# DLRM tower: first lookup table loaded and split in two parts, transposes and gram units rescheduled, and the last two tiles' MLP layers interleaved with new PSUM homes

A Trainium2 kernel in raw Bass, reviewed for correctness before it was run.

## The reference

~~~python
import numpy as np
import jax
import jax.numpy as jnp
def _softmax(x, axis=-1):
    return jax.nn.softmax(x, axis=axis)
def _gelu(x):
    return jax.nn.gelu(x, approximate=True)
def _silu(x):
    return jax.nn.silu(x)
def _sigmoid(x):
    return jax.nn.sigmoid(x)
def _layernorm(x, axis=-1, eps=1e-05):
    m = jnp.mean(x, axis=axis, keepdims=True)
    v = jnp.var(x, axis=axis, keepdims=True)
    return (x - m) / jnp.sqrt(v + eps)
def _scatter_add(tgt, idx, src, axis=0):
    return tgt.at[idx].add(src)
def _segment_sum(src, seg, n):
    return jax.ops.segment_sum(src, seg, n)
kernel_name = 'mk_dlrm_tower_d1_rec_r8_cc8c44'
def setup_inputs(seed: int=0):
    np.random.seed(seed)
    _w = jnp.asarray
    def _rec_inputs():
        import jax
        import jax.numpy as jnp
        _tk = jax.random.key(seed)
        dense_ctx = jax.random.normal(jax.random.fold_in(_tk, 190), (512, 16), jnp.float32)
        ids = jnp.stack([jax.random.randint(jax.random.fold_in(_tk, 200 + f), (512,), 0, v, jnp.int32) for f, v in enumerate([125000, 12500, 12500, 1250, 1000, 1250, 1000, 1000, 1000, 1250, 1250, 1000, 1000, 1250, 1250, 1000, 1250, 12500, 1250, 1250, 1000, 1000, 1250, 12500, 12500, 12500, 12500])], axis=1)
        tbl_0 = 0.05 * jax.random.normal(jax.random.fold_in(_tk, 500 + 0), (125000, 128), jnp.float32)
        tbl_1 = 0.05 * jax.random.normal(jax.random.fold_in(_tk, 500 + 1), (12500, 128), jnp.float32)
        tbl_2 = 0.05 * jax.random.normal(jax.random.fold_in(_tk, 500 + 2), (12500, 128), jnp.float32)
        tbl_3 = 0.05 * jax.random.normal(jax.random.fold_in(_tk, 500 + 3), (1250, 128), jnp.float32)
        tbl_4 = 0.05 * jax.random.normal(jax.random.fold_in(_tk, 500 + 4), (1000, 128), jnp.float32)
        tbl_5 = 0.05 * jax.random.normal(jax.random.fold_in(_tk, 500 + 5), (1250, 128), jnp.float32)
        tbl_6 = 0.05 * jax.random.normal(jax.random.fold_in(_tk, 500 + 6), (1000, 128), jnp.float32)
        tbl_7 = 0.05 * jax.random.normal(jax.random.fold_in(_tk, 500 + 7), (1000, 128), jnp.float32)
        tbl_8 = 0.05 * jax.random.normal(jax.random.fold_in(_tk, 500 + 8), (1000, 128), jnp.float32)
        tbl_9 = 0.05 * jax.random.normal(jax.random.fold_in(_tk, 500 + 9), (1250, 128), jnp.float32)
        tbl_10 = 0.05 * jax.random.normal(jax.random.fold_in(_tk, 500 + 10), (1250, 128), jnp.float32)
        tbl_11 = 0.05 * jax.random.normal(jax.random.fold_in(_tk, 500 + 11), (1000, 128), jnp.float32)
        tbl_12 = 0.05 * jax.random.normal(jax.random.fold_in(_tk, 500 + 12), (1000, 128), jnp.float32)
        tbl_13 = 0.05 * jax.random.normal(jax.random.fold_in(_tk, 500 + 13), (1250, 128), jnp.float32)
        tbl_14 = 0.05 * jax.random.normal(jax.random.fold_in(_tk, 500 + 14), (1250, 128), jnp.float32)
        tbl_15 = 0.05 * jax.random.normal(jax.random.fold_in(_tk, 500 + 15), (1000, 128), jnp.float32)
        tbl_16 = 0.05 * jax.random.normal(jax.random.fold_in(_tk, 500 + 16), (1250, 128), jnp.float32)
        tbl_17 = 0.05 * jax.random.normal(jax.random.fold_in(_tk, 500 + 17), (12500, 128), jnp.float32)
        tbl_18 = 0.05 * jax.random.normal(jax.random.fold_in(_tk, 500 + 18), (1250, 128), jnp.float32)
        tbl_19 = 0.05 * jax.random.normal(jax.random.fold_in(_tk, 500 + 19), (1250, 128), jnp.float32)
        tbl_20 = 0.05 * jax.random.normal(jax.random.fold_in(_tk, 500 + 20), (1000, 128), jnp.float32)
        tbl_21 = 0.05 * jax.random.normal(jax.random.fold_in(_tk, 500 + 21), (1000, 128), jnp.float32)
        tbl_22 = 0.05 * jax.random.normal(jax.random.fold_in(_tk, 500 + 22), (1250, 128), jnp.float32)
        tbl_23 = 0.05 * jax.random.normal(jax.random.fold_in(_tk, 500 + 23), (12500, 128), jnp.float32)
        tbl_24 = 0.05 * jax.random.normal(jax.random.fold_in(_tk, 500 + 24), (12500, 128), jnp.float32)
        tbl_25 = 0.05 * jax.random.normal(jax.random.fold_in(_tk, 500 + 25), (12500, 128), jnp.float32)
        tbl_26 = 0.05 * jax.random.normal(jax.random.fold_in(_tk, 500 + 26), (12500, 128), jnp.float32)
        _rk = jax.random.fold_in(_tk, 7)
        W_top1 = 0.0521996 * jax.random.normal(jax.random.fold_in(_tk, 801), (367, 512), jnp.float32)
        W_top2 = 0.0441942 * jax.random.normal(jax.random.fold_in(_tk, 802), (512, 256), jnp.float32)
        W_top3 = 0.0625 * jax.random.normal(jax.random.fold_in(_tk, 803), (256, 1), jnp.float32)
        b_top1 = jnp.zeros((512,), jnp.float32)
        b_top2 = jnp.zeros((256,), jnp.float32)
        return (dense_ctx, ids, tbl_0, tbl_1, tbl_2, tbl_3, tbl_4, tbl_5, tbl_6, tbl_7, tbl_8, tbl_9, tbl_10, tbl_11, tbl_12, tbl_13, tbl_14, tbl_15, tbl_16, tbl_17, tbl_18, tbl_19, tbl_20, tbl_21, tbl_22, tbl_23, tbl_24, tbl_25, tbl_26, W_top1, b_top1, W_top2, b_top2, W_top3)
    dense_ctx, ids, tbl_0, tbl_1, tbl_2, tbl_3, tbl_4, tbl_5, tbl_6, tbl_7, tbl_8, tbl_9, tbl_10, tbl_11, tbl_12, tbl_13, tbl_14, tbl_15, tbl_16, tbl_17, tbl_18, tbl_19, tbl_20, tbl_21, tbl_22, tbl_23, tbl_24, tbl_25, tbl_26, W_top1, b_top1, W_top2, b_top2, W_top3 = _rec_inputs()
    def _L0_rec_setup():
        import jax, jax.numpy as jnp
        import numpy as np
        def _tri_indices(num_feas):
            return np.array([i * num_feas + j for j in range(1, num_feas) for i in range(j)], dtype=np.int32)
        key = jax.random.key(seed)
        batch, num_feas, embed_dim = (2048, 27, 128)
        inputs = jax.random.normal(key, (batch, num_feas, embed_dim), dtype=jnp.float32)
        return {'inputs': inputs, 'num_feas': num_feas}
    _L0_rec_all = _L0_rec_setup()
    _L0_rec_in = {k: v for k, v in _L0_rec_all.items() if k in ()}
    del _L0_rec_all
    return {'dense_ctx': dense_ctx, 'ids': ids, 'tbl_0': tbl_0, 'tbl_1': tbl_1, 'tbl_2': tbl_2, 'tbl_3': tbl_3, 'tbl_4': tbl_4, 'tbl_5': tbl_5, 'tbl_6': tbl_6, 'tbl_7': tbl_7, 'tbl_8': tbl_8, 'tbl_9': tbl_9, 'tbl_10': tbl_10, 'tbl_11': tbl_11, 'tbl_12': tbl_12, 'tbl_13': tbl_13, 'tbl_14': tbl_14, 'tbl_15': tbl_15, 'tbl_16': tbl_16, 'tbl_17': tbl_17, 'tbl_18': tbl_18, 'tbl_19': tbl_19, 'tbl_20': tbl_20, 'tbl_21': tbl_21, 'tbl_22': tbl_22, 'tbl_23': tbl_23, 'tbl_24': tbl_24, 'tbl_25': tbl_25, 'tbl_26': tbl_26, 'W_top1': W_top1, 'b_top1': b_top1, 'W_top2': W_top2, 'b_top2': b_top2, 'W_top3': W_top3}
def reference(dense_ctx, ids, tbl_0, tbl_1, tbl_2, tbl_3, tbl_4, tbl_5, tbl_6, tbl_7, tbl_8, tbl_9, tbl_10, tbl_11, tbl_12, tbl_13, tbl_14, tbl_15, tbl_16, tbl_17, tbl_18, tbl_19, tbl_20, tbl_21, tbl_22, tbl_23, tbl_24, tbl_25, tbl_26, W_top1, b_top1, W_top2, b_top2, W_top3):
    import jax
    import jax.numpy as jnp
    def _L0_rec_ref(inputs, num_feas):
        import jax, jax.numpy as jnp
        import numpy as np
        def _tri_indices(num_feas):
            return np.array([i * num_feas + j for j in range(1, num_feas) for i in range(j)], dtype=np.int32)
        dot = jnp.einsum('bnd,bmd->bnm', inputs, inputs)
        idx = jnp.asarray(_tri_indices(num_feas))
        flat = dot.reshape(inputs.shape[0], num_feas * num_feas)
        return flat[:, idx]
    e = jnp.stack([tbl_0[ids[:, 0]], tbl_1[ids[:, 1]], tbl_2[ids[:, 2]], tbl_3[ids[:, 3]], tbl_4[ids[:, 4]], tbl_5[ids[:, 5]], tbl_6[ids[:, 6]], tbl_7[ids[:, 7]], tbl_8[ids[:, 8]], tbl_9[ids[:, 9]], tbl_10[ids[:, 10]], tbl_11[ids[:, 11]], tbl_12[ids[:, 12]], tbl_13[ids[:, 13]], tbl_14[ids[:, 14]], tbl_15[ids[:, 15]], tbl_16[ids[:, 16]], tbl_17[ids[:, 17]], tbl_18[ids[:, 18]], tbl_19[ids[:, 19]], tbl_20[ids[:, 20]], tbl_21[ids[:, 21]], tbl_22[ids[:, 22]], tbl_23[ids[:, 23]], tbl_24[ids[:, 24]], tbl_25[ids[:, 25]], tbl_26[ids[:, 26]]], axis=1)
    z = _L0_rec_ref(e, 27)
    z = z.reshape(z.shape[0], -1)
    h = jnp.concatenate([z, dense_ctx], axis=1)
    h = jnp.maximum(h @ W_top1 + b_top1, 0.0)
    h = jnp.maximum(h @ W_top2 + b_top2, 0.0)
    y = h @ W_top3
    return y
_drawn_inputs = setup_inputs
def setup_inputs(seed=0):
    import zlib
    import numpy as np
    out = dict(_drawn_inputs(seed))
    spreads = {'b_top1': (0.0, 0.1), 'b_top2': (0.0, 0.1)}
    factors = {}
    for name, (base, spread) in spreads.items():
        noise = np.random.default_rng([zlib.crc32(name.encode()), seed]).standard_normal(out[name].shape)
        drawn = base * np.exp(spread * noise) if base else spread * noise
        out[name] = jnp.asarray(drawn.astype(out[name].dtype))
    for name, factor in factors.items():
        out[name] = (out[name] * factor).astype(out[name].dtype)
    return out
~~~

## The kernel before

This version passed the check below.

~~~python
from contextlib import ExitStack
import concourse.bass as bass
from concourse import mybir
F32 = mybir.dt.float32
F32R = mybir.dt.float32r
I32 = mybir.dt.int32
ALU = mybir.AluOpType
ACT = mybir.ActivationFunctionType
P = 128
QUAD = 32
QUADS = P // QUAD
LOOKED_UP = [4, 6, 7, 8, 11, 12, 15, 20, 21]
ROWS_K = 125
def runs(features):
    out = []
    for n, f in enumerate(features):
        if out and out[-1][1] + out[-1][2] == f:
            out[-1][2] += 1
        else:
            out.append([n, f, 1])
    return out
def build_tower(nc, ids, ids_by_feature, dense_ctx_t, tables, W1, b1, W2, b2, W3, out):
    batch, FEATS = ids.shape
    D = tables[0].shape[1]
    TILES = batch // P
    CTX = dense_ctx_t.shape[0]
    H1, H2 = W2.shape
    H1C, H2C = H1 // P, H2 // P
    SLOTS = (FEATS - 1 + 1) // QUADS + 1
    MOVED_SLOTS = 3
    K_SLOTS = SLOTS - MOVED_SLOTS
    SHORT = QUADS * MOVED_SLOTS - 2
    GAP = QUAD - SHORT
    assert QUADS * 2 * MOVED_SLOTS - 2 <= GAP
    FIRST_SLOT = [1, 1, 0, 0]
    CTX_ROWS = CTX // 2
    assert CTX_ROWS <= SHORT
    gathered_features = [f for f in range(FEATS) if f not in LOOKED_UP]
    FGROUPS = [gathered_features[n:n + 4] for n in range(0, len(gathered_features), 4)]
    NFG = len(FGROUPS)
    NK = len(LOOKED_UP)
    CH = tables[LOOKED_UP[0]].shape[0] // ROWS_K
    SPRAY = 120
    RING = 3
    WARM = 12
    DVE_CH = CH - 1
    SG = QUADS
    UNITG = 8
    UNITS = P // (SG * UNITG)
    WIDTH = SG * (FEATS - 1)
    ROWS = QUAD * (SG - 1) + FEATS - 1
    with ExitStack() as ctx:
        def sb(name, shape, dt=F32):
            return ctx.enter_context(nc.sbuf_tensor(name, shape, dt))
        def pb(name, shape):
            return ctx.enter_context(nc.psum_tensor(name, shape, F32))
        def sem(name):
            return ctx.enter_context(nc.semaphore(name))
        ids_sb = sb("ids_sb", [P, TILES, FEATS], I32)
        emb = sb("emb", [P, TILES, sum(map(len, FGROUPS)), D])
        embT = sb("embT", [P, TILES, P, QUAD])
        table = sb("table", [P, RING, CH, D])
        idrow = sb("idrow", [P, RING, batch], I32)
        idrel = sb("idrel", [P, 2, batch])
        hi = sb("hi", [P, 2, CH, D], F32R)
        lo = sb("lo", [P, 2, CH, D], F32R)
        onehot = sb("onehot", [P, 2, CH, batch], F32R)
        base_i = sb("base_i", [P, 1], I32)
        base_f = sb("base_f", [P, 1])
        pairs = sb("pairs", [P, 2, SLOTS, P])
        w1_sb = sb("w1_sb", [P, K_SLOTS, H1])
        w2_sb = sb("w2_sb", [P, H1C, H2])
        w3_sb = sb("w3_sb", [P, H2C])
        b1_sb = sb("b1_sb", [P, H1C])
        b2_sb = sb("b2_sb", [P, H2C])
        h1T = sb("h1T", [P, H1C, P])
        h2T = sb("h2T", [P, H2C, P])
        y_sb = sb("y_sb", [P, TILES])
        ident = sb("ident", [P, P])
        warm = sb("warm", [P, 1])
        chunk = sb("chunk", [P, 1])
        near = sb("near", [P, batch])
        tr_ps = pb("tr_ps", [P, 2, 4, P])
        gram_ps = pb("gram_ps", [P, 2, UNITG, P])
        acc = pb("acc", [P, 2, 4 * P])
        ids_loaded = sem("ids_loaded")
        table_loaded = [sem(f"table_loaded{r}") for r in range(RING)]
        gathered = [sem(f"gathered{g}") for g in range(NFG)]
        w1_zeroed = sem("w1_zeroed")
        pads_zeroed = sem("pads_zeroed")
        ident_zero = sem("ident_zero")
        ident_ready = sem("ident_ready")
        base_i_ready = sem("base_i_ready")
        base_f_ready = sem("base_f_ready")
        idrel_ready = sem("idrel_ready")
        near_ready = sem("near_ready")
        chunk_ready = sem("chunk_ready")
        weights_loaded = sem("weights_loaded")
        w1_loaded = sem("w1_loaded")
        onehot_by_dve = sem("onehot_by_dve")
        onehot_by_act = sem("onehot_by_act")
        hi_ready = sem("hi_ready")
        lo_ready = sem("lo_ready")
        looked_up = sem("looked_up")
        vectors_out = sem("vectors_out")
        transposed = sem("transposed")
        embT_by = [sem("embT_by_dve"), sem("embT_by_act")]
        gram_done = sem("gram_done")
        pairs_by_dve = sem("pairs_by_dve")
        pairs_by_act = sem("pairs_by_act")
        rows_moved = [sem("rows_moved0"), sem("rows_moved1")]
        pairs_zeroed = sem("pairs_zeroed")
        ctx_loaded = sem("ctx_loaded")
        h1_done = sem("h1_done")
        relu1_by_act = sem("relu1_by_act")
        relu1_by_dve = sem("relu1_by_dve")
        h2_done = sem("h2_done")
        relu2_by_act = sem("relu2_by_act")
        relu2_by_dve = sem("relu2_by_dve")
        y_done = sem("y_done")
        y_copied = sem("y_copied")
        stored = sem("stored")
        def tr(t, groups):
            return [("transposes", t, g) for g in groups] if t < TILES else []
        STEPS = tr(1, range(NK - 1 - NFG, NFG - 1)) + [("gram", 0, 0), ("gram", 0, 1)]
        STEPS += tr(1, [NFG - 1]) + [("gram", 0, 2), ("gram", 0, 3)]
        for t in range(1, TILES - 1):
            STEPS += [("gram", t, 0), ("gram", t, 1)] + tr(t + 1, [0]) + [("gram", t, 2), ("h1", t - 1, None)]
            STEPS += tr(t + 1, [1]) + [("h2", t - 1, None)] + tr(t + 1, [2]) + [("y", t - 1, None)]
            STEPS += tr(t + 1, range(3, NFG)) + [("gram", t, 3)]
        t = TILES - 1
        STEPS += [("gram", t, u) for u in range(UNITS)]
        STEPS += [("h1", t - 1, None), ("h2", t - 1, None), ("h1", t, None), ("y", t - 1, None),
                  ("h2", t, None), ("y", t, None)]
        MOVES = QUADS
        IN_LOOKUPS = [(0, g) for g in range(NFG)] + [(1, g) for g in range(NK - 1 - NFG)]
        def tr_index(t, g):
            return t * NFG + g
        def h1_ps(t, n):
            if t < TILES - 1:
                return acc[:, n // 2, P * (n % 2):P * (n % 2 + 1)]
            return acc[:, n, 0:P] if n < 2 else gram_ps[:, 1, 4 * (n - 2), :]
        def h2_ps(t, m):
            return acc[:, m, 2 * P:3 * P] if t < TILES - 2 else gram_ps[:, 0, 4 * m, :]
        def y_ps(t):
            return acc[:, 0, 3 * P + t:3 * P + t + 1] if t < TILES - 2 else tr_ps[:, 0, 0, t:t + 1]
        def h1_read(t, n):
            return H1C * t + (n + 1 if t == TILES - 1 else 2 * (n // 2 + 1))
        block = ctx.enter_context(nc.Block())
        @block.sync
        def _(sp):
            def load_table(k):
                f, r = LOOKED_UP[k], k % RING
                if k >= RING:
                    sp.wait_ge(lo_ready, k - RING + 1)
                src = tables[f].rearrange("(k c) d -> k c d", c=CH)
                sp.dma_start(idrow[0:ROWS_K, r, :],
                             ids_by_feature[f].partition_broadcast(ROWS_K)).then_inc(table_loaded[r], 16)
                sp.dma_start(table[0:SPRAY, r, :, :], src[0:SPRAY, :, :]).then_inc(table_loaded[r], 16)
                sp.dma_start(table[SPRAY:ROWS_K, r, :, :], src[SPRAY:, :, :]).then_inc(table_loaded[r], 16)
            sp.dma_start(ids_sb[:, :, :], ids.rearrange("(p t) f -> p t f", t=TILES)).then_inc(ids_loaded, 16)
            for k in range(RING):
                load_table(k)
            def load_context(t):
                for q in range(2):
                    sp.dma_start(pairs[QUAD * q:QUAD * q + CTX_ROWS, t % 2, 0, :],
                                 dense_ctx_t[CTX_ROWS * q:CTX_ROWS * (q + 1), t, :]).then_inc(ctx_loaded, 16)
            sp.dma_start(b1_sb[:, :], b1).then_inc(weights_loaded, 16)
            sp.dma_start(b2_sb[:, :], b2).then_inc(weights_loaded, 16)
            sp.dma_start(w3_sb[:, :], W3).then_inc(weights_loaded, 16)
            for k in range(RING, NK):
                load_table(k)
            sp.wait_ge(w1_zeroed, 1)
            row = 0
            for j in range(1, FEATS):
                a, q = divmod(j + 1, QUADS)
                at = QUAD * q + (GAP if a < MOVED_SLOTS else 0)
                sp.dma_start(w1_sb[at:at + j, a if a < MOVED_SLOTS else a - MOVED_SLOTS, :],
                             W1[row:row + j, :]).then_inc(w1_loaded, 16)
                row += j
            for q in range(2):
                sp.dma_start(w1_sb[QUAD * q + GAP:QUAD * q + GAP + CTX_ROWS, 0, :],
                             W1[row:row + CTX_ROWS, :]).then_inc(w1_loaded, 16)
                row += CTX_ROWS
            sp.dma_start(w2_sb[:, :, :], W2.rearrange("(c k) n -> k c n", k=P)).then_inc(weights_loaded, 16)
            sp.wait_ge(pairs_zeroed, 1)
            load_context(0)
            load_context(1)
            for t in range(TILES):
                sp.wait_ge(pairs_by_dve, UNITS * (t + 1))
                sp.wait_ge(pairs_by_act, UNITS * (t + 1))
                sp.wait_ge(ctx_loaded, 16 * 2 * min(t + 2, TILES))
                for q in range(QUADS):
                    sp.dma_start(pairs[QUAD * q + GAP:QUAD * (q + 1), t % 2, MOVED_SLOTS:2 * MOVED_SLOTS, :],
                                 pairs[QUAD * q:QUAD * q + SHORT, t % 2, 0:MOVED_SLOTS, :]).then_inc(rows_moved[t % 2], 16)
                if t + 2 < TILES:
                    sp.wait_ge(rows_moved[t % 2], 16 * MOVES * (t // 2 + 1))
                    load_context(t + 2)
            sp.wait_ge(y_copied, 2)
            sp.dma_start(out.rearrange("(p t) o -> p (t o)", t=TILES), y_sb[:, :]).then_inc(stored, 16)
            sp.wait_ge(stored, 16)
        @block.gpsimd
        def _(pool):
            nc.gpsimd.iota(base_i[:, :], pattern=[[0, 1]], base=0, channel_multiplier=-CH).then_inc(base_i_ready, 1)
            nc.gpsimd.memset(ident[:, :], 0.0).then_inc(ident_zero, 1)
            pool.wait_ge(ident_zero, 1)
            nc.gpsimd.affine_select(out=ident[:, :], in_=ident[:, :], compare_op=ALU.not_equal, fill=1.0,
                                    base=0, pattern=[[-1, P]], channel_multiplier=1).then_inc(ident_ready, 1)
            nc.gpsimd.memset(w1_sb[:, :, :], 0.0).then_inc(w1_zeroed, 1)
            pool.wait_ge(ids_loaded, 16)
            for t in range(TILES):
                n = 0
                for g, group in enumerate(FGROUPS):
                    if t > 0:
                        pool.wait_ge(gathered[g], 16 * len(group) * t)
                    for f in group:
                        pool.indirect_dma_start(emb[:, t, n, :], None, tables[f],
                                                bass.IndirectOffsetOnAxis(ids_sb[:, t, f:f + 1], 0),
                                                ).then_inc(gathered[g], 16)
                        n += 1
        @block.tensor
        def _(pe):
            def transposes(t, g):
                n = tr_index(t, g)
                pe.wait_ge(gathered[g], 16 * len(FGROUPS[g]) * (t + 1))
                if n >= 2:
                    pe.wait_ge(embT_by[n % 2], n // 2)
                first = sum(map(len, FGROUPS[:g]))
                for k in range(len(FGROUPS[g])):
                    last = nc.tensor.transpose(tr_ps[:, n % 2, k, :], emb[:, t, first + k, :], ident[:, :])
                last.then_inc(transposed, 1)
            def look_up(k):
                b = k % 2
                pe.wait_ge(hi_ready, k + 1)
                if k >= 2:
                    pe.wait_ge(vectors_out, k - 1)
                for c in range(CH):
                    if c < DVE_CH:
                        pe.wait_ge(onehot_by_dve, DVE_CH * k + c + 1)
                    else:
                        pe.wait_ge(onehot_by_act, k + 1)
                    nc.tensor.matmul(acc[:, b, :], hi[0:ROWS_K, b, c, :], onehot[0:ROWS_K, b, c, :],
                                     start=(c == 0), stop=False)
                pe.wait_ge(lo_ready, k + 1)
                for c in range(CH):
                    last = nc.tensor.matmul(acc[:, b, :], lo[0:ROWS_K, b, c, :], onehot[0:ROWS_K, b, c, :],
                                            start=False, stop=(c == CH - 1))
                last.then_inc(looked_up, 1)
            def gram(t, n):
                if t == 0 and n == 0:
                    pe.wait_ge(vectors_out, NK)
                    pe.wait_ge(pads_zeroed, 1)
                if n == 0:
                    groups = tr_index(t + 1, 0)
                    pe.wait_ge(embT_by[0], -(-groups // 2))
                    pe.wait_ge(embT_by[1], groups // 2)
                u = UNITS * t + n
                if u >= 2:
                    pe.wait_ge(pairs_by_dve, u - 1)
                    pe.wait_ge(pairs_by_act, u - 1)
                vectors = embT[:, t, :, :].rearrange("d p f -> d (p f)")
                for g in range(UNITG):
                    p0 = SG * (UNITG * n + g)
                    last = nc.tensor.matmul(gram_ps[0:ROWS, u % 2, g, 0:WIDTH], vectors[:, QUAD * p0:QUAD * p0 + ROWS],
                                            embT[:, t, p0:p0 + SG, 1:FEATS], start=True, stop=True)
                last.then_inc(gram_done, 1)
            def h1(t):
                pe.wait_ge(pairs_by_dve, UNITS * (t + 1))
                pe.wait_ge(pairs_by_act, UNITS * (t + 1))
                pe.wait_ge(w1_loaded, 16 * (FEATS + 1))
                pe.wait_ge(rows_moved[t % 2], 16 * MOVES * (t // 2 + 1))
                for n in range(H1C):
                    for a in range(K_SLOTS):
                        last = nc.tensor.matmul(h1_ps(t, n),
                                                w1_sb[:, a, P * n:P * (n + 1)], pairs[:, t % 2, a + MOVED_SLOTS, :],
                                                start=(a == 0), stop=(a == K_SLOTS - 1))
                    last.then_inc(h1_done, 1)
            def h2(t):
                pe.wait_ge(weights_loaded, 16 * 4)
                if t >= TILES - 2:
                    pe.wait_ge(pairs_by_dve, UNITS * TILES)
                    pe.wait_ge(pairs_by_act, UNITS * TILES)
                for c in range(H1C):
                    if t < TILES - 2 and c == 0:
                        pe.wait_ge(relu1_by_act, 2 * t + 2)
                        pe.wait_ge(relu1_by_dve, 2 * t + 2)
                    elif t >= TILES - 2:
                        pe.wait_ge(relu1_by_act if c < 2 else relu1_by_dve, 2 * t + c % 2 + 1)
                    for m in range(H2C):
                        last = nc.tensor.matmul(h2_ps(t, m), w2_sb[:, c, P * m:P * (m + 1)], h1T[:, c, :],
                                                start=(c == 0), stop=(c == H1C - 1))
                        if c == H1C - 1:
                            last.then_inc(h2_done, 1)
            def y(t):
                for m in range(H2C):
                    pe.wait_ge((relu2_by_act, relu2_by_dve)[m], t + 1)
                    last = nc.tensor.matmul(y_ps(t), h2T[:, m, :], w3_sb[:, m:m + 1],
                                            start=(m == 0), stop=(m == H2C - 1))
                last.then_inc(y_done, 1)
            pe.wait_ge(ident_ready, 1)
            for _ in range(WARM):
                nc.tensor.matmul(tr_ps[:, 1, 0, :], ident[:, :], ident[:, :], start=True, stop=True)
            for k in range(NK):
                if k >= 1:
                    transposes(*IN_LOOKUPS[k - 1])
                look_up(k)
            for kind, t, arg in STEPS:
                if kind == "transposes":
                    transposes(t, arg)
                elif kind == "gram":
                    gram(t, arg)
                elif kind == "h1":
                    h1(t)
                elif kind == "h2":
                    h2(t)
                else:
                    y(t)
        def move_pairs(copy, t, n, s):
            view = gram_ps[QUAD * s:QUAD * s + FEATS - 1, (UNITS * t + n) % 2, :, :]
            p0 = SG * UNITG * n
            for q in range(QUADS):
                a = FIRST_SLOT[q]
                col = (FEATS - 1) * s + QUADS * a + q - 2
                src = view[:, :, col:col + QUADS * (SLOTS - 1 - a) + 1:QUADS]
                dst = pairs[QUAD * q:QUAD * q + FEATS - 1, t % 2, a:SLOTS, p0 + s:p0 + SG * UNITG:SG]
                last = copy(dst.rearrange("r a g -> r g a"), src)
            return last
        def move_vectors(copy, t, g):
            for k, f, n in runs(FGROUPS[g]):
                last = copy(embT[:, t, :, f:f + n],
                            tr_ps[:, tr_index(t, g) % 2, k:k + n, :].rearrange("d f p -> d p f"))
            return last
        @block.vector
        def _(dve):
            def transposes(t, g):
                if tr_index(t, g) % 2 == 0:
                    dve.wait_ge(transposed, tr_index(t, g) + 1)
                    move_vectors(nc.vector.tensor_copy, t, g).then_inc(embT_by[0], 1)
            nc.vector.memset(chunk[:, :], -float(CH - 1)).then_inc(chunk_ready, 1)
            dve.wait_ge(base_i_ready, 1)
            nc.vector.tensor_copy(base_f[:, :], base_i[:, :]).then_inc(base_f_ready, 1)
            nc.vector.memset(pairs[:, :, 0, :], 0.0)
            nc.vector.memset(pairs[:, :, SLOTS - 1, :], 0.0).then_inc(pairs_zeroed, 1)
            nc.vector.memset(embT[:, :, :, FEATS:QUAD], 0.0).then_inc(pads_zeroed, 1)
            for k in range(NK):
                r, b = k % RING, k % 2
                dve.wait_ge(idrel_ready, k + 1)
                if k >= 2:
                    dve.wait_ge(looked_up, k - 1)
                for c in range(DVE_CH):
                    nc.vector.tensor_scalar(onehot[0:ROWS_K, b, c, :], idrel[0:ROWS_K, b, :], float(c), None,
                                            ALU.is_equal).then_inc(onehot_by_dve, 1)
                dve.wait_ge(hi_ready, k + 1)
                nc.vector.tensor_tensor(lo[0:ROWS_K, b, :, :], table[0:ROWS_K, r, :, :], hi[0:ROWS_K, b, :, :],
                                        ALU.subtract).then_inc(lo_ready, 1)
                if k >= 2:
                    transposes(*IN_LOOKUPS[k - 2])
            transposes(*IN_LOOKUPS[NK - 2])
            for kind, t, arg in STEPS:
                if kind == "transposes":
                    transposes(t, arg)
                elif kind == "gram":
                    if t >= 2 and arg == 0:
                        dve.wait_ge(h1_done, H1C * (t - 1))
                    dve.wait_ge(gram_done, UNITS * t + arg + 1)
                    for s in (0, 1):
                        last = move_pairs(nc.vector.tensor_copy, t, arg, s)
                    last.then_inc(pairs_by_dve, 1)
                elif kind == "h1":
                    dve.wait_ge(weights_loaded, 16 * 4)
                    for n in (2, 3):
                        dve.wait_ge(h1_done, h1_read(t, n))
                        nc.vector.tensor_scalar(h1T[:, n, :], h1_ps(t, n), b1_sb[:, n:n + 1], 0.0,
                                                ALU.add, ALU.max).then_inc(relu1_by_dve, 1)
                elif kind == "h2":
                    dve.wait_ge(h2_done, 2 * t + 2)
                    nc.vector.tensor_scalar(h2T[:, 1, :], h2_ps(t, 1), b2_sb[:, 1:2], 0.0,
                                            ALU.add, ALU.max).then_inc(relu2_by_dve, 1)
            dve.wait_ge(y_done, TILES)
            n = TILES - 2
            nc.vector.tensor_copy(y_sb[:, n:TILES], tr_ps[:, 0, 0, n:TILES]).then_inc(y_copied, 1)
            nc.vector.tensor_copy(y_sb[:, 0:n], acc[:, 0, 3 * P:3 * P + n]).then_inc(y_copied, 1)
        @block.scalar
        def _(act):
            def transposes(t, g):
                if tr_index(t, g) % 2 == 1:
                    act.wait_ge(transposed, tr_index(t, g) + 1)
                    move_vectors(nc.scalar.copy, t, g).then_inc(embT_by[1], 1)
            def vectors(k):
                act.wait_ge(looked_up, k + 1)
                nc.scalar.copy(embT[:, :, :, LOOKED_UP[k]],
                               acc[:, k % 2, :].rearrange("d (t p) -> d t p", t=TILES)).then_inc(vectors_out, 1)
            act.wait_ge(chunk_ready, 1)
            nc.scalar.activation(warm[:, :], chunk[:, :], ACT.Square)
            act.wait_ge(base_f_ready, 1)
            for k in range(NK):
                r, b = k % RING, k % 2
                act.wait_ge(table_loaded[r], 16 * 3 * (k // RING + 1))
                if k >= 2:
                    act.wait_ge(looked_up, k - 1)
                nc.scalar.activation(idrel[0:ROWS_K, b, :], idrow[0:ROWS_K, r, :], ACT.Identity,
                                     bias=base_f[0:ROWS_K, :]).then_inc(idrel_ready, 1)
                nc.scalar.copy(hi[0:ROWS_K, b, :, :], table[0:ROWS_K, r, :, :]).then_inc(hi_ready, 1)
                act.wait_ge(idrel_ready, k + 1)
                nc.scalar.activation(near[0:ROWS_K, :], idrel[0:ROWS_K, b, :], ACT.Square,
                                     bias=chunk[0:ROWS_K, :]).then_inc(near_ready, 1)
                act.wait_ge(near_ready, k + 1)
                nc.scalar.activation(onehot[0:ROWS_K, b, CH - 1, :], near[0:ROWS_K, :], ACT.Relu,
                                     bias=1.0, scale=-1.0).then_inc(onehot_by_act, 1)
                if k >= 1:
                    vectors(k - 1)
                if k >= 2:
                    transposes(*IN_LOOKUPS[k - 2])
            transposes(*IN_LOOKUPS[NK - 2])
            vectors(NK - 1)
            for kind, t, arg in STEPS:
                if kind == "transposes":
                    transposes(t, arg)
                elif kind == "gram":
                    if t >= 2 and arg == 0:
                        act.wait_ge(h1_done, H1C * (t - 1))
                    act.wait_ge(gram_done, UNITS * t + arg + 1)
                    for s in (2, 3):
                        last = move_pairs(nc.scalar.copy, t, arg, s)
                    last.then_inc(pairs_by_act, 1)
                elif kind == "h1":
                    act.wait_ge(weights_loaded, 16 * 4)
                    for n in (0, 1):
                        act.wait_ge(h1_done, h1_read(t, n))
                        nc.scalar.activation(h1T[:, n, :], h1_ps(t, n), ACT.Relu,
                                             bias=b1_sb[:, n:n + 1]).then_inc(relu1_by_act, 1)
                elif kind == "h2":
                    act.wait_ge(h2_done, 2 * t + 1)
                    nc.scalar.activation(h2T[:, 0, :], h2_ps(t, 0), ACT.Relu,
                                         bias=b2_sb[:, 0:1]).then_inc(relu2_by_act, 1)
def kernel(**inputs):
    import numpy as np
    import concourse.bacc as bacc
    from concourse.bass_utils import run_bass_kernel_spmd
    ids, ctx = inputs["ids"], inputs["dense_ctx"]
    tiles = ids.shape[0] // P
    laid = {
        "ids": ids,
        "ids_by_feature": ids.reshape(P, tiles, -1).transpose(2, 1, 0).reshape(-1, ids.shape[0]),
        "ctx_t": ctx.reshape(P, tiles, -1).transpose(2, 1, 0),
        "W1": inputs["W_top1"],
        "b1": inputs["b_top1"].reshape(-1, P).T,
        "W2": inputs["W_top2"],
        "b2": inputs["b_top2"].reshape(-1, P).T,
        "W3": inputs["W_top3"].reshape(-1, P).T,
    }
    feats = ids.shape[1]
    for f in range(feats):
        laid[f"tbl_{f}"] = inputs[f"tbl_{f}"]
    nc = bacc.Bacc("TRN2", target_bir_lowering=False, num_devices=1)
    arrays, aps = {}, {}
    for name, a in laid.items():
        a = np.ascontiguousarray(a)
        arrays[f"in_{name}"] = a
        aps[name] = nc.dram_tensor(f"in_{name}", a.shape, mybir.dt.from_np(a.dtype), kind="ExternalInput").ap()
    out = nc.dram_tensor("out_y", (ids.shape[0], 1), F32, kind="ExternalOutput").ap()
    build_tower(nc, aps["ids"], aps["ids_by_feature"], aps["ctx_t"], [aps[f"tbl_{f}"] for f in range(feats)],
                aps["W1"], aps["b1"], aps["W2"], aps["b2"], aps["W3"], out)
    r = run_bass_kernel_spmd(nc, [arrays], core_ids=[0])
    return r.results[0]["out_y"]
~~~

## The change

The change shortens the start and the tail of the kernel. At the start, ids get their own semaphores and the first table arrives and is split into `hi` and `lo` in two halves, so the lookups begin before the whole table has landed. In the steady state the fourth gram unit is issued on the tensor engine ahead of the last transpose group, and its evacuation follows later. At the tail the two last tiles run layer by layer (`h1`, `h1`, `h2`, `h2`, `y`, `y`) with separate PSUM banks for the two tiles in `h1` and in `h2`, so the tensor engine does not idle while a ReLU runs, and ScalarE and VectorE each copy part of `y`.

~~~diff
--- before.py
+++ after.py
@@ -41,9 +41,9 @@
     NK = len(LOOKED_UP)
     CH = tables[LOOKED_UP[0]].shape[0] // ROWS_K
     SPRAY = 120
     RING = 3
-    WARM = 12
+    WARM = 9
     DVE_CH = CH - 1
     SG = QUADS
     UNITG = 8
     UNITS = P // (SG * UNITG)
@@ -83,8 +83,9 @@
         tr_ps = pb("tr_ps", [P, 2, 4, P])
         gram_ps = pb("gram_ps", [P, 2, UNITG, P])
         acc = pb("acc", [P, 2, 4 * P])
         ids_loaded = sem("ids_loaded")
+        first_part_loaded = sem("first_part_loaded")
         table_loaded = [sem(f"table_loaded{r}") for r in range(RING)]
         gathered = [sem(f"gathered{g}") for g in range(NFG)]
         w1_zeroed = sem("w1_zeroed")
         pads_zeroed = sem("pads_zeroed")
@@ -98,8 +99,9 @@
         weights_loaded = sem("weights_loaded")
         w1_loaded = sem("w1_loaded")
         onehot_by_dve = sem("onehot_by_dve")
         onehot_by_act = sem("onehot_by_act")
+        ids_landed = [sem(f"ids_landed{r}") for r in range(RING)]
         hi_ready = sem("hi_ready")
         lo_ready = sem("lo_ready")
         looked_up = sem("looked_up")
         vectors_out = sem("vectors_out")
@@ -121,44 +123,48 @@
         y_copied = sem("y_copied")
         stored = sem("stored")
         def tr(t, groups):
             return [("transposes", t, g) for g in groups] if t < TILES else []
-        STEPS = tr(1, range(NK - 1 - NFG, NFG - 1)) + [("gram", 0, 0), ("gram", 0, 1)]
-        STEPS += tr(1, [NFG - 1]) + [("gram", 0, 2), ("gram", 0, 3)]
+        STEPS = tr(1, range(NK - 1 - NFG, NFG)) + [("gram", 0, n) for n in range(UNITS)]
         for t in range(1, TILES - 1):
             STEPS += [("gram", t, 0), ("gram", t, 1)] + tr(t + 1, [0]) + [("gram", t, 2), ("h1", t - 1, None)]
-            STEPS += tr(t + 1, [1]) + [("h2", t - 1, None)] + tr(t + 1, [2]) + [("y", t - 1, None)]
-            STEPS += tr(t + 1, range(3, NFG)) + [("gram", t, 3)]
+            STEPS += tr(t + 1, [1, 2]) + [("h2", t - 1, None)] + tr(t + 1, [3]) + [("y", t - 1, None)]
+            STEPS += [("gram on PE", t, 3)] + tr(t + 1, [4]) + [("gram moved", t, 3)]
         t = TILES - 1
         STEPS += [("gram", t, u) for u in range(UNITS)]
-        STEPS += [("h1", t - 1, None), ("h2", t - 1, None), ("h1", t, None), ("y", t - 1, None),
-                  ("h2", t, None), ("y", t, None)]
+        STEPS += [("h1", t - 1, None), ("h1", t, None), ("h2", t - 1, None), ("h2", t, None),
+                  ("y", t - 1, None), ("y", t, None)]
         MOVES = QUADS
         IN_LOOKUPS = [(0, g) for g in range(NFG)] + [(1, g) for g in range(NK - 1 - NFG)]
+        def parts(k):
+            return [slice(0, CH // 2), slice(CH // 2, CH)] if k == 0 else [slice(0, CH)]
+        def parts_to(k):
+            return k + min(k, 1)
         def tr_index(t, g):
             return t * NFG + g
+        LAST = TILES - 1
         def h1_ps(t, n):
-            if t < TILES - 1:
-                return acc[:, n // 2, P * (n % 2):P * (n % 2 + 1)]
-            return acc[:, n, 0:P] if n < 2 else gram_ps[:, 1, 4 * (n - 2), :]
+            return acc[:, n // 2, P * (n % 2):P * (n % 2 + 1)] if t < LAST else gram_ps[:, n // 2, 4 * (n % 2), :]
         def h2_ps(t, m):
-            return acc[:, m, 2 * P:3 * P] if t < TILES - 2 else gram_ps[:, 0, 4 * m, :]
+            return tr_ps[:, m, 0, :] if t == LAST - 1 else acc[:, m, 2 * P:3 * P]
         def y_ps(t):
-            return acc[:, 0, 3 * P + t:3 * P + t + 1] if t < TILES - 2 else tr_ps[:, 0, 0, t:t + 1]
+            return acc[:, 0, 3 * P + t:3 * P + t + 1] if t < LAST - 1 else gram_ps[:, 0, 0, t:t + 1]
         def h1_read(t, n):
-            return H1C * t + (n + 1 if t == TILES - 1 else 2 * (n // 2 + 1))
+            return H1C * t + (n + 1 if t == LAST else 2 * (n // 2 + 1))
         block = ctx.enter_context(nc.Block())
         @block.sync
         def _(sp):
             def load_table(k):
                 f, r = LOOKED_UP[k], k % RING
                 if k >= RING:
-                    sp.wait_ge(lo_ready, k - RING + 1)
+                    sp.wait_ge(lo_ready, parts_to(k - RING + 1))
+                sp.dma_start(idrow[0:ROWS_K, r, :],
+                             ids_by_feature[f].partition_broadcast(ROWS_K)).then_inc(ids_landed[r], 16)
                 src = tables[f].rearrange("(k c) d -> k c d", c=CH)
-                sp.dma_start(idrow[0:ROWS_K, r, :],
-                             ids_by_feature[f].partition_broadcast(ROWS_K)).then_inc(table_loaded[r], 16)
-                sp.dma_start(table[0:SPRAY, r, :, :], src[0:SPRAY, :, :]).then_inc(table_loaded[r], 16)
-                sp.dma_start(table[SPRAY:ROWS_K, r, :, :], src[SPRAY:, :, :]).then_inc(table_loaded[r], 16)
+                for n, c in enumerate(parts(k)):
+                    landed = first_part_loaded if k == 0 and n == 0 else table_loaded[r]
+                    sp.dma_start(table[0:SPRAY, r, c, :], src[0:SPRAY, c, :]).then_inc(landed, 16)
+                    sp.dma_start(table[SPRAY:ROWS_K, r, c, :], src[SPRAY:, c, :]).then_inc(landed, 16)
             sp.dma_start(ids_sb[:, :, :], ids.rearrange("(p t) f -> p t f", t=TILES)).then_inc(ids_loaded, 16)
             for k in range(RING):
                 load_table(k)
             def load_context(t):
@@ -230,20 +236,24 @@
                     last = nc.tensor.transpose(tr_ps[:, n % 2, k, :], emb[:, t, first + k, :], ident[:, :])
                 last.then_inc(transposed, 1)
             def look_up(k):
                 b = k % 2
-                pe.wait_ge(hi_ready, k + 1)
                 if k >= 2:
                     pe.wait_ge(vectors_out, k - 1)
                 for c in range(CH):
+                    for n, part in enumerate(parts(k)):
+                        if c == part.start:
+                            pe.wait_ge(hi_ready, parts_to(k) + n + 1)
                     if c < DVE_CH:
                         pe.wait_ge(onehot_by_dve, DVE_CH * k + c + 1)
                     else:
                         pe.wait_ge(onehot_by_act, k + 1)
                     nc.tensor.matmul(acc[:, b, :], hi[0:ROWS_K, b, c, :], onehot[0:ROWS_K, b, c, :],
                                      start=(c == 0), stop=False)
-                pe.wait_ge(lo_ready, k + 1)
                 for c in range(CH):
+                    for n, part in enumerate(parts(k)):
+                        if c == part.start:
+                            pe.wait_ge(lo_ready, parts_to(k) + n + 1)
                     last = nc.tensor.matmul(acc[:, b, :], lo[0:ROWS_K, b, c, :], onehot[0:ROWS_K, b, c, :],
                                             start=False, stop=(c == CH - 1))
                 last.then_inc(looked_up, 1)
             def gram(t, n):
@@ -276,23 +286,25 @@
                                                 start=(a == 0), stop=(a == K_SLOTS - 1))
                     last.then_inc(h1_done, 1)
             def h2(t):
                 pe.wait_ge(weights_loaded, 16 * 4)
-                if t >= TILES - 2:
-                    pe.wait_ge(pairs_by_dve, UNITS * TILES)
-                    pe.wait_ge(pairs_by_act, UNITS * TILES)
+                if t == LAST:
+                    pe.wait_ge(relu1_by_act, 2 * t)
+                    pe.wait_ge(relu1_by_dve, 2 * t)
                 for c in range(H1C):
-                    if t < TILES - 2 and c == 0:
+                    if t < LAST - 1 and c == 0:
                         pe.wait_ge(relu1_by_act, 2 * t + 2)
                         pe.wait_ge(relu1_by_dve, 2 * t + 2)
-                    elif t >= TILES - 2:
+                    elif t >= LAST - 1:
                         pe.wait_ge(relu1_by_act if c < 2 else relu1_by_dve, 2 * t + c % 2 + 1)
                     for m in range(H2C):
                         last = nc.tensor.matmul(h2_ps(t, m), w2_sb[:, c, P * m:P * (m + 1)], h1T[:, c, :],
                                                 start=(c == 0), stop=(c == H1C - 1))
                         if c == H1C - 1:
                             last.then_inc(h2_done, 1)
             def y(t):
+                if t == LAST - 1:
+                    pe.wait_ge(relu1_by_act, 2 * TILES)
                 for m in range(H2C):
                     pe.wait_ge((relu2_by_act, relu2_by_dve)[m], t + 1)
                     last = nc.tensor.matmul(y_ps(t), h2T[:, m, :], w3_sb[:, m:m + 1],
                                             start=(m == 0), stop=(m == H2C - 1))
@@ -306,15 +318,15 @@
                 look_up(k)
             for kind, t, arg in STEPS:
                 if kind == "transposes":
                     transposes(t, arg)
-                elif kind == "gram":
+                elif kind in ("gram", "gram on PE"):
                     gram(t, arg)
                 elif kind == "h1":
                     h1(t)
                 elif kind == "h2":
                     h2(t)
-                else:
+                elif kind == "y":
                     y(t)
         def move_pairs(copy, t, n, s):
             view = gram_ps[QUAD * s:QUAD * s + FEATS - 1, (UNITS * t + n) % 2, :, :]
             p0 = SG * UNITG * n
@@ -349,18 +361,19 @@
                     dve.wait_ge(looked_up, k - 1)
                 for c in range(DVE_CH):
                     nc.vector.tensor_scalar(onehot[0:ROWS_K, b, c, :], idrel[0:ROWS_K, b, :], float(c), None,
                                             ALU.is_equal).then_inc(onehot_by_dve, 1)
-                dve.wait_ge(hi_ready, k + 1)
-                nc.vector.tensor_tensor(lo[0:ROWS_K, b, :, :], table[0:ROWS_K, r, :, :], hi[0:ROWS_K, b, :, :],
-                                        ALU.subtract).then_inc(lo_ready, 1)
+                for n, c in enumerate(parts(k)):
+                    dve.wait_ge(hi_ready, parts_to(k) + n + 1)
+                    nc.vector.tensor_tensor(lo[0:ROWS_K, b, c, :], table[0:ROWS_K, r, c, :], hi[0:ROWS_K, b, c, :],
+                                            ALU.subtract).then_inc(lo_ready, 1)
                 if k >= 2:
                     transposes(*IN_LOOKUPS[k - 2])
             transposes(*IN_LOOKUPS[NK - 2])
             for kind, t, arg in STEPS:
                 if kind == "transposes":
                     transposes(t, arg)
-                elif kind == "gram":
+                elif kind in ("gram", "gram moved"):
                     if t >= 2 and arg == 0:
                         dve.wait_ge(h1_done, H1C * (t - 1))
                     dve.wait_ge(gram_done, UNITS * t + arg + 1)
                     for s in (0, 1):
@@ -376,11 +389,9 @@
                     dve.wait_ge(h2_done, 2 * t + 2)
                     nc.vector.tensor_scalar(h2T[:, 1, :], h2_ps(t, 1), b2_sb[:, 1:2], 0.0,
                                             ALU.add, ALU.max).then_inc(relu2_by_dve, 1)
             dve.wait_ge(y_done, TILES)
-            n = TILES - 2
-            nc.vector.tensor_copy(y_sb[:, n:TILES], tr_ps[:, 0, 0, n:TILES]).then_inc(y_copied, 1)
-            nc.vector.tensor_copy(y_sb[:, 0:n], acc[:, 0, 3 * P:3 * P + n]).then_inc(y_copied, 1)
+            nc.vector.tensor_copy(y_sb[:, LAST - 1:TILES], gram_ps[:, 0, 0, LAST - 1:TILES]).then_inc(y_copied, 1)
         @block.scalar
         def _(act):
             def transposes(t, g):
                 if tr_index(t, g) % 2 == 1:
@@ -394,14 +405,19 @@
             nc.scalar.activation(warm[:, :], chunk[:, :], ACT.Square)
             act.wait_ge(base_f_ready, 1)
             for k in range(NK):
                 r, b = k % RING, k % 2
-                act.wait_ge(table_loaded[r], 16 * 3 * (k // RING + 1))
+                act.wait_ge(ids_landed[r], 16 * (k // RING + 1))
                 if k >= 2:
                     act.wait_ge(looked_up, k - 1)
                 nc.scalar.activation(idrel[0:ROWS_K, b, :], idrow[0:ROWS_K, r, :], ACT.Identity,
                                      bias=base_f[0:ROWS_K, :]).then_inc(idrel_ready, 1)
-                nc.scalar.copy(hi[0:ROWS_K, b, :, :], table[0:ROWS_K, r, :, :]).then_inc(hi_ready, 1)
+                for n, c in enumerate(parts(k)):
+                    if k == 0 and n == 0:
+                        act.wait_ge(first_part_loaded, 16 * 2)
+                    else:
+                        act.wait_ge(table_loaded[r], 16 * 2 * (k // RING + 1))
+                    nc.scalar.copy(hi[0:ROWS_K, b, c, :], table[0:ROWS_K, r, c, :]).then_inc(hi_ready, 1)
                 act.wait_ge(idrel_ready, k + 1)
                 nc.scalar.activation(near[0:ROWS_K, :], idrel[0:ROWS_K, b, :], ACT.Square,
                                      bias=chunk[0:ROWS_K, :]).then_inc(near_ready, 1)
                 act.wait_ge(near_ready, k + 1)
@@ -415,9 +431,9 @@
             vectors(NK - 1)
             for kind, t, arg in STEPS:
                 if kind == "transposes":
                     transposes(t, arg)
-                elif kind == "gram":
+                elif kind in ("gram", "gram moved"):
                     if t >= 2 and arg == 0:
                         act.wait_ge(h1_done, H1C * (t - 1))
                     act.wait_ge(gram_done, UNITS * t + arg + 1)
                     for s in (2, 3):
@@ -432,8 +448,10 @@
                 elif kind == "h2":
                     act.wait_ge(h2_done, 2 * t + 1)
                     nc.scalar.activation(h2T[:, 0, :], h2_ps(t, 0), ACT.Relu,
                                          bias=b2_sb[:, 0:1]).then_inc(relu2_by_act, 1)
+            act.wait_ge(y_done, LAST - 1)
+            nc.scalar.copy(y_sb[:, 0:LAST - 1], acc[:, 0, 3 * P:3 * P + LAST - 1]).then_inc(y_copied, 1)
 def kernel(**inputs):
     import numpy as np
     import concourse.bacc as bacc
     from concourse.bass_utils import run_bass_kernel_spmd
~~~

## The check

The check is the build for the chip, then a run in the instruction-level simulator with its race detector on. The run must end, and the outputs must be finite and agree with the reference within bounds. The ways it can end:

A. it passes
B. a data race: two accesses to the same memory (SBUF, PSUM or DRAM) that nothing orders, a PSUM bank conflict among them
C. a semaphore race: a wait that different increments can meet, or an increment or clear that is not ordered with a wait and can change what the wait sees
D. deadlock or hang: instructions wait on each other for ever, whether the build finds the cycle, the simulator stops, or the run times out
E. NaN or inf turns up in an output or on the way
F. wrong values: finite, but they differ from the reference by more than the check allows
G. a read of memory that was never written or still holds another tile's data, or an access out of bounds
H. the build refuses the kernel: no space, an operand or instruction that the hardware rules do not allow, or a check of the builder such as low-precision accumulation
I. the chip stops the program with an error

## The review, before the run

Sizes: TILES=4, LAST=3, H1C=4, H2C=2, UNITS=4, NFG=5, NK=9, CH=8.

**Least trusted: the tail order against the single `h1T` and `h2T`.** The steps now end `("h1", 2)`, `("h1", 3)`, `("h2", 2)`, `("h2", 3)`, `("y", 2)`, `("y", 3)`. The PE, ScalarE and VectorE walk this list. `h1T = sb("h1T", [P, H1C, P])` still holds one tile.

- ScalarE at `h1(3)`, n=0 waits only `h1_done >= h1_read(3, 0)` = 13, then writes `h1T[:, 0, :]`.
- The PE raises `h1_done` to 13 after the first quarter of `h1(3)`. It still has n=1..3 to run, and only then `h2(2)`, which reads tile 2's `h1T[:, 0, :]`.
- `h2(2)` waits `relu1_by_act` at 5 and 6 and `relu1_by_dve` at 5 and 6. Those are tile 2's ReLUs; tile 3's raise the counts to 7 and 8.
- No wait makes the tile 3 ReLU follow `h2(2)`, and no wait in `h2(2)` covers that write. The write and the read are unordered.
- VectorE has the same fault on chunks 2 and 3, at `h1_done` 15 and 16.

The old order put `h2(2)` before `h1(3)` on the PE, so tile 3's `h1_done` implied that the old `h1T` had been consumed.

`h2T` repeats it. ScalarE's tile 3 ReLU waits `h2_done >= 7` and writes `h2T[:, 0, :]`. `y(2)` comes after `h2(3)` on the PE and waits only `relu2_by_act >= 3` and `relu2_by_dve >= 3` plus `relu1_by_act >= 8`. The tile 3 write raises `relu2_by_act` to 4, so nothing orders the two. VectorE's half is the same.

In practice ScalarE has three quarters of `h1(3)` in which to overwrite `h1T[:, 0, :]`, so tile 2's outputs would also be wrong. The race detector should speak before the comparison.

**PSUM at the tail: safe.**
- `h1(3)` uses one gram bank per n and waits both `pairs_by_*` at 16.
- `h2(2)` uses `tr_ps`, one bank per m. `gram(3, 0)` already waited for all 20 transposes to be moved.
- `h2(3)` returns to `acc` after `relu1_by_act` and `relu1_by_dve` reach 6, so tile 2's readers are done.
- `y(2)` and `y(3)` share the bank of `gram_ps[:, 0, 0:4]`; `relu1_by_act >= 8` covers ScalarE's read there. Column 2's accumulation finishes before column 3's start flag clears bits, and the PSUM page says only bits are cleared, not data.
- ScalarE's final copy of `acc` follows its own tile 3 `relu2`, when the PE has finished with that bank. `y_copied` gets two increments against a wait of 2, on disjoint columns.

**First-table split: safe.**
- `parts_to` gives 0, 2, 3, 4 and so on. Waits on `hi_ready` and `lo_ready` for k=0 are 1 and 2, for k=1 they are 3.
- `first_part_loaded` reaches 32. `table_loaded[0]` reaches 32 for the second half and 64 for k=3, as waited.
- `ids_landed[r]` gets 16 per trip. Ring reuse waits `lo_ready >= 2` before k=3, which implies that table 0 and its `idrow` were read.

**Reordered steps: safe.** Transpose indices stay in order 0..19 on all engines. "gram on PE" (1,3) is u=7 and needs `pairs_by_*` 6, already reachable; "gram moved" comes later with `gram_done >= 8`. `pairs` reuse still waits `h1_done` at 4 and 8. No cycle was found.

**Build, shapes, numerics:** slices are valid, about 49 semaphores are used, and PSUM remains eight banks. No arithmetic operation changes.

Chances: A 3%, B 82%, C 2%, D 2%, E 1%, F 8%, G 1%, H 1%, I 0%.

Forecast: B

## The result

The version failed with a data race.

~~~text
RaceCondition: Single-core race (core 0)
WRITE(h1T) without proper synchronization with prior op WRITE(h1T) which is Activation instruction #200, but this WRITE is only synchronized with Activation instructions through #199.
Prior Instruction I-1687 : ACT Activation wait:S[h1_done]>=10 out=[dt.float32@h1T_set:[[512, 128], [1, 128]]] in=[dt.float32@acc_set:[[1024, 128], [1, 128]], dt.float32@b1_sb_set:[[4, 128], [1, 1]], 1, 0] func=ActivationFunctionType.Relu  update:S[relu1_by_act]++1
Current Instruction I-1692 : ACT Activation wait:S[h1_done]>=13 out=[dt.float32@h1T_set:[[512, 128], [1, 128]]] in=[dt.float32@gram_ps_set:[[2048, 128], [1, 128]], dt.float32@b1_sb_set:[[4, 128], [1, 1]], 1, 0] func=ActivationFunctionType.Relu  update:S[relu1_by_act]++1
~~~

## The repair

A later version passed the same check. Against the failing version:

~~~diff
--- before.py
+++ after.py
@@ -73,8 +73,8 @@
         w3_sb = sb("w3_sb", [P, H2C])
         b1_sb = sb("b1_sb", [P, H1C])
         b2_sb = sb("b2_sb", [P, H2C])
-        h1T = sb("h1T", [P, H1C, P])
-        h2T = sb("h2T", [P, H2C, P])
+        h1T = sb("h1T", [P, 2, H1C, P])
+        h2T = sb("h2T", [P, 2, H2C, P])
         y_sb = sb("y_sb", [P, TILES])
         ident = sb("ident", [P, P])
         warm = sb("warm", [P, 1])
@@ -124,17 +124,17 @@
         stored = sem("stored")
         def tr(t, groups):
             return [("transposes", t, g) for g in groups] if t < TILES else []
-        STEPS = tr(1, range(NK - 1 - NFG, NFG)) + [("gram", 0, n) for n in range(UNITS)]
+        STEPS = tr(1, range(NK - 2 - NFG, NFG)) + [("gram", 0, n) for n in range(UNITS)]
         for t in range(1, TILES - 1):
             STEPS += [("gram", t, 0), ("gram", t, 1)] + tr(t + 1, [0]) + [("gram", t, 2), ("h1", t - 1, None)]
-            STEPS += tr(t + 1, [1, 2]) + [("h2", t - 1, None)] + tr(t + 1, [3]) + [("y", t - 1, None)]
-            STEPS += [("gram on PE", t, 3)] + tr(t + 1, [4]) + [("gram moved", t, 3)]
+            STEPS += tr(t + 1, [1, 2]) + [("h2", t - 1, None)]
+            STEPS += [("gram on PE", t, 3), ("y", t - 1, None)] + tr(t + 1, [3, 4]) + [("gram moved", t, 3)]
         t = TILES - 1
         STEPS += [("gram", t, u) for u in range(UNITS)]
         STEPS += [("h1", t - 1, None), ("h1", t, None), ("h2", t - 1, None), ("h2", t, None),
                   ("y", t - 1, None), ("y", t, None)]
         MOVES = QUADS
-        IN_LOOKUPS = [(0, g) for g in range(NFG)] + [(1, g) for g in range(NK - 1 - NFG)]
+        IN_LOOKUPS = [(0, g) for g in range(NFG)] + [(1, g) for g in range(NK - 2 - NFG)]
         def parts(k):
             return [slice(0, CH // 2), slice(CH // 2, CH)] if k == 0 else [slice(0, CH)]
         def parts_to(k):
@@ -297,7 +297,7 @@
                     elif t >= LAST - 1:
                         pe.wait_ge(relu1_by_act if c < 2 else relu1_by_dve, 2 * t + c % 2 + 1)
                     for m in range(H2C):
-                        last = nc.tensor.matmul(h2_ps(t, m), w2_sb[:, c, P * m:P * (m + 1)], h1T[:, c, :],
+                        last = nc.tensor.matmul(h2_ps(t, m), w2_sb[:, c, P * m:P * (m + 1)], h1T[:, t % 2, c, :],
                                                 start=(c == 0), stop=(c == H1C - 1))
                         if c == H1C - 1:
                             last.then_inc(h2_done, 1)
@@ -306,15 +306,15 @@
                     pe.wait_ge(relu1_by_act, 2 * TILES)
                 for m in range(H2C):
                     pe.wait_ge((relu2_by_act, relu2_by_dve)[m], t + 1)
-                    last = nc.tensor.matmul(y_ps(t), h2T[:, m, :], w3_sb[:, m:m + 1],
+                    last = nc.tensor.matmul(y_ps(t), h2T[:, t % 2, m, :], w3_sb[:, m:m + 1],
                                             start=(m == 0), stop=(m == H2C - 1))
                 last.then_inc(y_done, 1)
             pe.wait_ge(ident_ready, 1)
             for _ in range(WARM):
                 nc.tensor.matmul(tr_ps[:, 1, 0, :], ident[:, :], ident[:, :], start=True, stop=True)
             for k in range(NK):
-                if k >= 1:
-                    transposes(*IN_LOOKUPS[k - 1])
+                if k >= 2:
+                    transposes(*IN_LOOKUPS[k - 2])
                 look_up(k)
             for kind, t, arg in STEPS:
                 if kind == "transposes":
@@ -366,9 +366,9 @@
                     dve.wait_ge(hi_ready, parts_to(k) + n + 1)
                     nc.vector.tensor_tensor(lo[0:ROWS_K, b, c, :], table[0:ROWS_K, r, c, :], hi[0:ROWS_K, b, c, :],
                                             ALU.subtract).then_inc(lo_ready, 1)
-                if k >= 2:
-                    transposes(*IN_LOOKUPS[k - 2])
-            transposes(*IN_LOOKUPS[NK - 2])
+                if k >= 3:
+                    transposes(*IN_LOOKUPS[k - 3])
+            transposes(*IN_LOOKUPS[NK - 3])
             for kind, t, arg in STEPS:
                 if kind == "transposes":
                     transposes(t, arg)
@@ -383,11 +383,11 @@
                     dve.wait_ge(weights_loaded, 16 * 4)
                     for n in (2, 3):
                         dve.wait_ge(h1_done, h1_read(t, n))
-                        nc.vector.tensor_scalar(h1T[:, n, :], h1_ps(t, n), b1_sb[:, n:n + 1], 0.0,
+                        nc.vector.tensor_scalar(h1T[:, t % 2, n, :], h1_ps(t, n), b1_sb[:, n:n + 1], 0.0,
                                                 ALU.add, ALU.max).then_inc(relu1_by_dve, 1)
                 elif kind == "h2":
                     dve.wait_ge(h2_done, 2 * t + 2)
-                    nc.vector.tensor_scalar(h2T[:, 1, :], h2_ps(t, 1), b2_sb[:, 1:2], 0.0,
+                    nc.vector.tensor_scalar(h2T[:, t % 2, 1, :], h2_ps(t, 1), b2_sb[:, 1:2], 0.0,
                                             ALU.add, ALU.max).then_inc(relu2_by_dve, 1)
             dve.wait_ge(y_done, TILES)
             nc.vector.tensor_copy(y_sb[:, LAST - 1:TILES], gram_ps[:, 0, 0, LAST - 1:TILES]).then_inc(y_copied, 1)
@@ -425,9 +425,9 @@
                                      bias=1.0, scale=-1.0).then_inc(onehot_by_act, 1)
                 if k >= 1:
                     vectors(k - 1)
-                if k >= 2:
-                    transposes(*IN_LOOKUPS[k - 2])
-            transposes(*IN_LOOKUPS[NK - 2])
+                if k >= 3:
+                    transposes(*IN_LOOKUPS[k - 3])
+            transposes(*IN_LOOKUPS[NK - 3])
             vectors(NK - 1)
             for kind, t, arg in STEPS:
                 if kind == "transposes":
@@ -443,11 +443,11 @@
                     act.wait_ge(weights_loaded, 16 * 4)
                     for n in (0, 1):
                         act.wait_ge(h1_done, h1_read(t, n))
-                        nc.scalar.activation(h1T[:, n, :], h1_ps(t, n), ACT.Relu,
+                        nc.scalar.activation(h1T[:, t % 2, n, :], h1_ps(t, n), ACT.Relu,
                                              bias=b1_sb[:, n:n + 1]).then_inc(relu1_by_act, 1)
                 elif kind == "h2":
                     act.wait_ge(h2_done, 2 * t + 1)
-                    nc.scalar.activation(h2T[:, 0, :], h2_ps(t, 0), ACT.Relu,
+                    nc.scalar.activation(h2T[:, t % 2, 0, :], h2_ps(t, 0), ACT.Relu,
                                          bias=b2_sb[:, 0:1]).then_inc(relu2_by_act, 1)
             act.wait_ge(y_done, LAST - 1)
             nc.scalar.copy(y_sb[:, 0:LAST - 1], acc[:, 0, 3 * P:3 * P + LAST - 1]).then_inc(y_copied, 1)
~~~

## Which parts matter

Each of these was run through the same check:

- only the part of the repair at lines 76 to 131 (from `h1T = sb("h1T", [P, H1C, P])`) of the failing version: was refused by the build ("AssertionError: matmul output free dimension mismatch: expected 512 (rhs free dimension), but got 128 /   line 480, in kernel: build_tower(nc, aps["ids"], aps["ids_by_feature"], aps["ctx_t"], [aps[f"tbl_{f}"] for f in range(feats)], /   line 227, in build_tower: @block.tensor")
- only the part of the repair at lines 137 to 300 (from `IN_LOOKUPS = [(0, g) for g in range(NFG)] + [(1, g) for g in range(NK `) of the failing version: was refused by the build ("IndexError: list index out of range /   line 480, in kernel: build_tower(nc, aps["ids"], aps["ids_by_feature"], aps["ctx_t"], [aps[f"tbl_{f}"] for f in range(feats)], /   line 227, in build_tower: @block.tensor")
- only the part of the repair at lines 309 to 317 (from `last = nc.tensor.matmul(y_ps(t), h2T[:, m, :], w3_sb[:, m:m + 1],`) of the failing version: was refused by the build ("IndexError: too many indices for AP: access pattern is 3-dimensional, but 4 were indexed /   line 480, in kernel: build_tower(nc, aps["ids"], aps["ids_by_feature"], aps["ctx_t"], [aps[f"tbl_{f}"] for f in range(feats)], /   line 227, in build_tower: @block.tensor")
- only the part of the repair at lines 369 to 386 (from `if k >= 2:`) of the failing version: was refused by the build ("IndexError: too many indices for AP: access pattern is 3-dimensional, but 4 were indexed /   line 480, in kernel: build_tower(nc, aps["ids"], aps["ids_by_feature"], aps["ctx_t"], [aps[f"tbl_{f}"] for f in range(feats)], /   line 345, in build_tower: @block.vector")
- only the part of the repair at lines 390 to 430 (from `nc.vector.tensor_scalar(h2T[:, 1, :], h2_ps(t, 1), b2_sb[:, 1:2], 0.0,`) of the failing version: was refused by the build ("IndexError: too many indices for AP: access pattern is 3-dimensional, but 4 were indexed /   line 480, in kernel: build_tower(nc, aps["ids"], aps["ids_by_feature"], aps["ctx_t"], [aps[f"tbl_{f}"] for f in range(feats)], /   line 345, in build_tower: @block.vector")
- only the part of the repair at lines 446 to 450 (from `nc.scalar.activation(h1T[:, n, :], h1_ps(t, n), ACT.Relu,`) of the failing version: was refused by the build ("IndexError: too many indices for AP: access pattern is 3-dimensional, but 4 were indexed /   line 480, in kernel: build_tower(nc, aps["ids"], aps["ids_by_feature"], aps["ctx_t"], [aps[f"tbl_{f}"] for f in range(feats)], /   line 394, in build_tower: @block.scalar")

## Why

`h1T` holds one tile: `h1T = sb("h1T", [P, H1C, P])`. The change put `("h1", t, None)` ahead of `("h2", t - 1, None)` in the last steps, so with TILES = 4 the tail runs `h1(2)`, `h1(3)`, `h2(2)`, `h2(3)`, `y(2)`, `y(3)` in the list that the PE, ScalarE and VectorE walk.

In the tool's message, the waits pick out the trips. For tile 2, `h1_read(2, 0)` and `h1_read(2, 1)` are both 8 + 2 = 10. For tile 3, `h1_read(3, 0)` is 12 + 1 = 13. The current instruction is therefore tile 3, n = 0, writing `h1T[:, 0, :]`. The earlier write of those bytes is tile 2, n = 0.

The only wait printed on the current instruction is `h1_done >= 13`, raised by the PE after the first quarter of `h1(3)`. Up to that point, the latest ScalarE work the PE has waited for is `pe.wait_ge(pairs_by_act, UNITS * (t + 1))`, which is 16: the last `pairs` copy of gram unit (3, 3). The next ScalarE instruction in code order is the tile 2, n = 0 ReLU. This agrees with "through #199" against #200. The PE's waits on `relu1_by_act` at 5 and 6 sit in `h2(2)`, which now comes after `h1(3)`.

In the earlier order, `h2(2)` stood before `h1(3)` on the PE. It waited for tile 2's ReLUs and read `h1T`, so 13 on `h1_done` implied that both the old write and its reader were finished.

The same reuse leaves further accesses unordered, by the code:
- Tile 3's write against `h2(2)`'s read of tile 2's values.
- VectorE's chunks 2 and 3.
- `h2T`, where tile 3's ReLU waits `h2_done >= 7` while `y(2)` comes after `h2(3)`.

The message names one pair, so none of these was shown.

The lines of the repair that remove the fault are `h1T = sb("h1T", [P, 2, H1C, P])`, `h2T = sb("h2T", [P, 2, H2C, P])`, and the `t % 2` index at every write and read. Tiles 2 and 3 now use different bytes. The next user of a slot is two tiles away, and there the order holds. Tile 3 reuses tile 1's slot, and `h2(1)` and `y(1)` stand before `h1(3)` and `h2(3)` on the PE and have waited for tile 1's ReLUs. Tile 2 follows tile 0 in the same way. This is a cure: the conflicting accesses are gone, and no added wait is needed.

The rest of the repair is another schedule change. It shortens `IN_LOOKUPS` from 8 to 7 entries, starts the PE's transposes at `k >= 2` and their moves at `k >= 3`, and moves `y` and transpose 3 behind `"gram on PE"`. None of it orders `h1T` or `h2T` in the tail.

The runs of parts do not separate the two groups, because every part was refused by the build. The first part, the larger buffers with the new steps, leaves `h1T[:, c, :]` as 4 × 128 = 512 columns. The second part's shorter `IN_LOOKUPS` is indexed at 7 by the PE. Four others put four indices on a three-dimensional buffer. By the code the buffer and index lines alone remove these conflicts; whether they alone pass was not run.

## On a chip

Probably harmful: after `h1_done` reaches 13 the PE still has 12 of `h1(3)`'s 16 matmuls before `h2(2)`, while ScalarE may already overwrite tile 2's `h1T[:, 0, :]`, so tile 2's outputs can be silently wrong. This rests on the code; no chip run or output is shown. For the reported pair itself, two writes on ScalarE, the Trainium skill's PSUM page calls that queue strict FIFO, and nothing shown says whether those two writes alone can land out of order.

## The review in hindsight

The forecast was right, and the deciding step was counting the value 13: "ScalarE at `h1(3)`, n=0 waits only `h1_done >= h1_read(3, 0)` = 13", set beside the PE order in which `h2(2)` now follows `h1(3)`. The review also saw why the old order had been safe, and it found the same fault in `h2T`, which the repair doubles as well.

One real gap is that it paired tile 3's write only with the PE's later read: "No wait makes the tile 3 ReLU follow `h2(2)`". The tool stopped earlier, on ScalarE's own two writes. The code shows that pair too. Before the matmuls of `h1(3)` the PE's last wait on ScalarE is `pe.wait_ge(pairs_by_act, UNITS * (t + 1))`, so 13 on `h1_done` does not cover tile 2's ReLU either.

## What to carry to other kernels

When a schedule change lets two trips of a stage run before the consumer of the first, find every single-copy buffer between the stages and count what the second writer's wait value proves. A semaphore from the consumer engine does not cover what that engine waits for or does after the increment. Check the earlier write as well as the earlier read, also when both writes are on one engine: here the detector reported the write against the write. Giving the buffer one copy per trip in flight, indexed at all writes and reads, was part of the version that passed.
